# A change to a kernel

A Trainium2 kernel in raw Bass. Each change is traced through the code before it is run; then its result is given, and at the end why.

## The inputs

From the reference program:

~~~python
kernel_name = 'mk_adaln_ffn_d1_seqx_r2_b56b73'
~~~

The reference program's inputs, by name, type and shape:

~~~text
x: float32 [16, 512, 512]
fside_Bx1x1024x16_0: float32 [16, 1, 512, 16]
cond_1024: float32 [16, 512]
L0_cond_W: float32 [512, 512]
L0_cond_fc_bias: float32 [512]
L0_ffn_w_router: float32 [512, 16]
L0_ffn_b_router: float32 [16]
L0_ffn_w1: float32 [2048, 512]
L0_ffn_b1: float32 [2048]
L0_ffn_w2: float32 [512, 2048]
L0_ffn_b2: float32 [512]
~~~

## The kernel

This version passes the check below. Parts that the changes do not touch are left out, as marked.

~~~python
from contextlib import ExitStack
import concourse.bass as bass
from concourse import mybir
P = 128
NB = 16
NTOK = 512
D = 512
NE = 16
KC = D // P
TOPK = 4
ROWS = NB * NTOK
TILE = 512
FULL = (ROWS * TOPK - NE * (TILE - 1) + TILE - 1) // TILE
HALF = TILE // 2
HALVES = (ROWS * TOPK - FULL * TILE + NE * (HALF - 1)) // HALF
NTILE = FULL + (HALVES + 1) // 2
SLOTS = 4 * NB
LAG = 30
RING = 12
LRING = RING * TILE
LREG = LRING + TILE // 2
W = D + 16
RANK = 16
SUM = 256
NSUM = ROWS // SUM
ZP = 6 * RANK
ZB = ZP + 2
WARM = 48
PRE = 46
LATE = 36
MORE = 39, 43, 55
FOUR = 42
EARLY = 12
AHEAD = EARLY + 8
REST = 256
REST_TABLE = 512
PACED = SLOTS + 13
ALU = mybir.AluOpType
ACT = mybir.ActivationFunctionType
AX = mybir.AxisListType
F32 = mybir.dt.float32
F32R = mybir.dt.float32r
BF16 = mybir.dt.bfloat16
I32 = mybir.dt.int32
LOWRANK_SCALE = 1.0 / (512 * 16)
HI, LO = 0, 1
def unlocked_by(j):
    return (j + 19) // 4 - 1 if j < FULL else NB
def chunks(j):
    return 2 if j == NTILE - 1 and HALVES % 2 == 1 else 4
def experts(j):
    return 1 if j < FULL else chunks(j) // 2
def x_buffer(s):
    return s if s < 4 else s % 2
def x_in(s):
    return 16 if s < 4 else 16 * ((s - 4) // 2 + 2)
def row_buffer(b):
    return b % 3 if b < 6 else b % 2
def rows_sent(b):
    return 64 * sum(row_buffer(i) == row_buffer(b) for i in range(b + 1))
def rows_before(b):
    return max((i for i in range(b) if row_buffer(i) == row_buffer(b)), default=None)
def result_buffers():
    used, at = [], {}
# ... lines 65 to 69 left out
RESULT_BUFFER = result_buffers()
def result_buffer(j):
    return RESULT_BUFFER[j]
def results_sent(j):
    return 16 * sum(chunks(i) for i in range(j + 1) if result_buffer(i) == result_buffer(j))
def results_before(j):
    return max((i for i in range(j) if result_buffer(i) == result_buffer(j)), default=None)
def turn_counts():
    batch, tile, n, taken, bank = {}, {}, 0, [], []
# ... lines 79 to 96 left out
    bank = [n % 2 if n < first else (n - first + 2) % 3 if n < 4 * FOUR else n % 4 for n in range(count)]
    return bank, last_users(bank)
TURN_BATCH, TURN_TILE, TAKEN, TURN_BANK, TURN_USER = turn_counts()
RESULT_BANK, RESULT_USER = result_banks()
# ... lines 101 to 104 left out
def adaln_ffn(nc, xT, xrow, fvT, fuT, cond, fc, wT, wrT, br, w1T, b1T, w2T, b2R, outT):
    with ExitStack() as ctx:
        def sb(name, shape, dt):
            return ctx.enter_context(nc.sbuf_tensor(name, shape, dt))
        def sem(name):
            return ctx.enter_context(nc.semaphore(name))
        xg = nc.dram_tensor("xg", (LREG * NE, W), F32, kind="Internal").ap()
        yt = nc.dram_tensor("yt", (ROWS * TOPK, D), F32, kind="Internal").ap()
        table = nc.dram_tensor("table", (P, 8), I32, kind="Internal").ap()
        gbd = nc.dram_tensor("gbd", (NB, D), F32, kind="Internal").ap()
# ... lines 115 to 131 left out
        upper = sb("upper", [P, P], BF16)
        ones = sb("ones", [P, P], BF16)
        base = sb("base", [P, NE], BF16)
# ... lines 135 to 150 left out
        lim = sb("lim", [P, NE], F32)
        ix = sb("ix", [P, 3, 4, TOPK], I32)
        thr = sb("thr", [NE, NE], F32)
        cmp = sb("cmp", [NE, NE], F32)
        small = sb("small", [NE, 12], F32)
        tpair = sb("tpair", [NE, 2], BF16)
        tpos = sb("tpos", [NE, 1], I32)
        tval = sb("tval", [NE, 2, 4], I32)
        hval = sb("hval", [NE, 2, 4], I32)
        thalf = sb("thalf", [NE, 2], I32)
        hoff = sb("hoff", [NE, 2], F32)
        tzero = sb("tzero", [P, 2, 4], I32)
        tabi = sb("tabi", [P, 2, 2, 4], I32)
# ... lines 164 to 171 left out
        lay = [ctx.enter_context(nc.psum_tensor(f"lay{c}", [P, 512], F32)) for c in range(2)]
        trn = [ctx.enter_context(nc.psum_tensor(f"trn{c}", [P, 512], F32)) for c in range(2)]
        hid = ctx.enter_context(nc.psum_tensor("hid", [P, 512], F32))
        rps = ctx.enter_context(nc.psum_tensor("rps", [P, 512], F32))
        yps = [ctx.enter_context(nc.psum_tensor(f"yps{c}", [P, 512], F32)) for c in range(2)]
        turned = [trn[0], trn[1], lay[0]]
        second_out = [yps[0], yps[1], lay[1], rps]
        over, slot, stop8 = lexp, lsub, top
        fcr = ys[0:NE, 0, 0, :]
        gb = ys[0:NE, 0, 1, :]
        wst = gr[:, 0, :, 0:D]
        spare, ebase, cnt, fold, fnew, isnew, tover, tdif, twice, tsec, tnum, tskip = (
            small[:, n:n + 1] for n in range(12))
        lgT = fu[:, :]
        gs = stx[:, 2:4, :].rearrange("p n d -> p (n d)").rearrange("p (k t) -> p k t", k=KC)
        wls = w2l[:, 0:8, :].rearrange("p (k h) d -> p k h d", h=2)
        uw = w2l[0:ZB, 12, :]
        zs = w2l[0:ZB, 13, :]
        vw = w2l[:, 14, 0:KC * 6 * RANK].rearrange("p (k a h r) -> p k a h r", k=KC, a=3, h=2)
        w2h = xs[:, :, :, :, :].rearrange("p n k h t -> p (n k h) t")
# ... lines 192 to 201 left out
               + [grow[:, n, 2 * m:2 * m + 2, 0:D] for n in range(2) for m in range(2)]
               + [gr[:, n, 2 * m:2 * m + 2, 0:D] for n in range(2) for m in range(2)]
               + [w1f[:, 2 * m:2 * m + 2, :] for m in range(8)])
        gri = gr[:, :, :, :].bitcast(I32)
        s_w = [sem(f"s_w_{k}") for k in range(KC)]
        s_x = [sem(f"s_x_{n}") for n in range(4)]
        s_fv, s_fu, s_c, s_br, s_gb, s_ws, s_t0, s_tb, s_pad, s_b2 = (
            sem(n) for n in ("s_fv", "s_fu", "s_c", "s_br", "s_gb", "s_ws", "s_t0", "s_tb", "s_pad", "s_b2"))
        s_sc = [[sem(f"s_sc_{n}_{q}") for q in range(4)] for n in range(3)]
        s_y = [sem(f"s_y_{n}") for n in range(5)]
        s_yin = [sem(f"s_yin_{n}") for n in range(len(yin))]
        s_xr = [sem(f"s_xr_{n}") for n in range(len(xin))]
        s_out = [sem(f"s_out_{n}") for n in range(4)]
        s_last = [sem(f"s_last_{n}") for n in range(2)]
        s_gr = [sem(f"s_gr_{n}") for n in range(2)]
        g_z, g_id, g_up, g_tok, g_k, g_s, g_pace = (
            sem(n) for n in ("g_z", "g_id", "g_up", "g_tok", "g_k", "g_s", "g_pace"))
        p_z, p_w, p_r, p_lt, p_rk, p_cnt, p_pos, p_tn, p_f1, p_y = (
            sem(n) for n in ("p_z", "p_w", "p_r", "p_lt", "p_rk", "p_cnt", "p_pos", "p_tn", "p_f1", "p_y"))
        a_wh, a_xh, a_v, a_u, a_z, a_gel, a_exp, a_tn, a_hv, a_hh, a_w1, a_w2, a_p2, a_one, a_y = (
            sem(n) for n in ("a_wh", "a_xh", "a_v", "a_u", "a_z", "a_gel", "a_exp", "a_tn", "a_hv", "a_hh",
                             "a_w1", "a_w2", "a_p2", "a_one", "a_y"))
        v_c, v_gb, v_wl, v_xl, v_v, v_u, v_z, v_tn, v_id, v_lg, v_k, v_sub, v_keep, v_ms = (
            sem(n) for n in ("v_c", "v_gb", "v_wl", "v_xl", "v_v", "v_u", "v_z", "v_tn", "v_id", "v_lg",
                             "v_k", "v_sub", "v_keep", "v_ms"))
        v_sv, v_macc, v_ix, v_ta, v_tb, v_hl, v_w1, v_w2, v_p2, v_y, v_one, v_cnt, v_sum = (
            sem(n) for n in ("v_sv", "v_macc", "v_ix", "v_ta", "v_tb", "v_hl", "v_w1", "v_w2", "v_p2", "v_y", "v_one", "v_cnt", "v_sum"))
        block = ctx.enter_context(nc.Block())
        @block.sync
        def _(sp):
            def load_x(s):
                if s >= 4:
                    sp.wait_ge(v_xl, s - 3 if s < 6 else s - 1)
                sp.dma_start(stx[:, x_buffer(s), :], xT[s]).then_inc(s_x[x_buffer(s)], 16)
            def load_v(b):
                if b > 0:
                    sp.wait_ge(v_v, b)
                sp.dma_start(fv[:, :, :], fvT[b]).then_inc(s_fv, 16)
            def load_u(b):
                if b > 0:
# ... lines 242 to 249 left out
            for k in range(KC):
                sp.dma_start(wst[:, k, :], wT[k]).then_inc(s_w[k], 16)
            sp.dma_start(fu[0:ZP, :], fuT[0]).then_inc(s_fu, 16)
            load_v(1)
            sp.wait_ge(s_gb, 16)
            sp.dma_start(fu[ZP:ZB, :], gbd[0:1, :].broadcast_to([2, D])).then_inc(s_fu, 16)
            load_x(4)
            load_x(5)
            sp.wait_ge(v_c, 2)
            for dst, src in ((brc[0:NE, :], br), (wrz[:, :, 0:NE], wrT), (b1c[:, :], b1T)):
                sp.dma_start(dst, src).then_inc(s_br, 16)
            sp.wait_ge(g_z, 5)
            sp.dma_start(table, tzero[:, :, :].rearrange("p h f -> p (h f)")).then_inc(s_t0, 16)
            r = [sp.alloc_register(f"r_sp{n}") for n in range(4)]
            def load_tile(j):
                b = unlocked_by(j)
                if j >= FULL:
                    sp.wait_ge(s_tb, 16 * (NB + 2))
                    b = NB - 1
                else:
                    sp.wait_ge(s_tb, 16 * (b + 1))
                n, size = (experts(j), HALF) if j >= FULL else (1, TILE)
                at = []
                for h in range(n):
                    sp.reg_load(r[2 * (j % 2) + h], table[j:j + 1, 4 * h + 1:4 * h + 2])
                    at.append(sp.snap(r[2 * (j % 2) + h], min_val=0, max_val=LREG * NE - size))
                for i in range(b + 1):
                    if i + 3 > b or i == 5:
                        for q in range(4):
                            sp.wait_ge(s_sc[row_buffer(i)][q], rows_sent(i))
                if j >= FULL:
                    sp.wait_ge(s_pad, 16 * NE)
                if j < 2:
                    sp.wait_ge(v_wl, KC)
                else:
                    sp.wait_ge(p_tn, TURN_TILE[j - 2, 3] + 1)
                    sp.wait_ge(v_id, j - 1)
                    sp.wait_ge(v_w1, per_half(j - 2))
                for h in range(n):
                    sp.dma_start(gr[:, j % 2, size // P * h:size // P * (h + 1), :], xg[bass.DynSlice(at[h], size), :].rearrange(
                        "(p c) d -> p c d", p=P)).then_inc(s_gr[j % 2], 16)
                sp.dma_start(tabi[:, j % 2, :, :].rearrange("p h f -> p (h f)"),
                             table[j:j + 1, :].broadcast_to([P, 8])).then_inc(s_gr[j % 2], 16)
# ... lines 293 to 301 left out
            for s in range(LAG + NTILE):
# ... lines 303 to 310 left out
                if 2 <= s < 2 + NE:
                    sp.dma_start(w1f[:, s - 2, :], w1T[s - 2]).then_inc(s_ws, 16)
                    sp.dma_start(w2f[:, s - 2, :], w2T[s - 2]).then_inc(s_ws, 16)
                if LAG <= s < LAG + 3 * NE and (s - LAG) % 3 == 0:
                    e = (s - LAG) // 3
                    sp.dma_start(xg[e * LREG:e * LREG + HALF, :],
                                 xrow.rearrange("r d -> (r d)")[0:HALF * W].rearrange("(r d) -> r d", d=W)
                                 ).then_inc(s_pad, 16)
                if j in (-4, -2):
                    load_tile(j // 2 + 2)
                if 2 <= j + 2 < NTILE:
                    load_tile(j + 2)
                if s == SLOTS + 16:
                    sp.wait_ge(p_tn, TURN_BATCH[SLOTS - 1] + 1)
                    sp.wait_ge(v_ix, NB)
                    sp.wait_ge(v_p2, NE)
                    sp.wait_ge(v_w2, PRE)
                    sp.wait_ge(p_lt, NB)
                    sp.wait_ge(v_u, NB)
                    sp.dma_start(b2f[:, :], b2R).then_inc(s_b2, 16)
                if s == SLOTS + 16 + 8:
                    for n in (3, 4):
# ... lines 333 to 335 left out
            for n, j in enumerate((NTILE - 2, NTILE - 1)):
                sp.wait_ge(p_tn, TURN_TILE[j, chunks(j) - 1] + 1)
                sp.wait_ge(v_id, j + 1)
                for m in range(2):
# ... lines 340 to 373 left out
        def _(pool):
# ... lines 375 to 377 left out
            pool.memset(tzero[:, :, 0:2], 0).then_inc(g_z, 1)
            pool.memset(tzero[:, :, 2:4], HALF).then_inc(g_z, 1)
            pool.wait_ge(g_z, 5)
            pool.affine_select(out=idf[:, :], in_=idf[:, :], compare_op=ALU.not_equal, fill=1.0, base=0,
                               pattern=[[-1, P]], channel_multiplier=1).then_inc(g_id, 1)
            pool.affine_select(out=upper[:, :], in_=upper[:, :], compare_op=ALU.is_ge, fill=1.0, base=0,
                               pattern=[[-1, P]], channel_multiplier=1).then_inc(g_up, 1)
            for p, each, first in ((0, LRING, 0), (32, HALF, HALF), (64, 0, 1)):
                pool.wait_ge(g_up, 1 + p // 32)
                pool.iota(base[p:p + 1, :], [[each, NE]], base=first, channel_multiplier=0,
                          allow_small_or_imprecise_dtypes=True).then_inc(g_up, 1)
            pool.wait_ge(g_up, 4)
            pool.iota(tokid[:, :], [[TOPK * P, SLOTS]], base=0, channel_multiplier=TOPK).then_inc(g_tok, 1)
            pool.iota(thr[:, :], [[TILE, NE]], base=TILE, channel_multiplier=0,
                      allow_small_or_imprecise_dtypes=True).then_inc(g_k, 1)
            pool.iota(spare[:, :], [[0, 1]], base=96, channel_multiplier=1,
                      allow_small_or_imprecise_dtypes=True).then_inc(g_k, 1)
            pool.iota(ebase[:, :], [[0, 1]], base=HALF, channel_multiplier=LREG,
                      allow_small_or_imprecise_dtypes=True).then_inc(g_k, 1)
            for values in (tval, hval):
                pool.iota(values[:, :, 0], [[0, 2]], base=0, channel_multiplier=1).then_inc(g_k, 1)
                pool.memset(values[:, :, 1:4], 0).then_inc(g_k, 1)
            pool.iota(twice[:, :], [[0, 1]], base=2 * 96, channel_multiplier=2,
                      allow_small_or_imprecise_dtypes=True).then_inc(g_k, 1)
            pool.iota(hoff[:, :], [[HALF, 2]], base=0, channel_multiplier=0,
                      allow_small_or_imprecise_dtypes=True).then_inc(g_k, 1)
            pool.iota(lim[:, :], [[LREG, NE]], base=LREG, channel_multiplier=0,
                      allow_small_or_imprecise_dtypes=True).then_inc(g_k, 1)
            pool.iota(order[:, :], [[1, 2]], base=0, channel_multiplier=2).then_inc(g_k, 1)
            pool.memset(sumk[:, :], 0.0).then_inc(g_s, 1)
            for k in range(KC):
# ... lines 409 to 412 left out
            def rest(s, n):
                if paced[0] > 0:
                    pool.wait_ge(g_pace, paced[0])
                idle = w2l[:, NE - 1, 0:n].bitcast(F32) if s < SLOTS + 7 else rep[:, :, :].rearrange("p q e -> p (q e)")
                pool.memset(idle, 0.0).then_inc(g_pace, 1)
                paced[0] += 1
            def stop():
                pool.memset(pace[:, :], 0.0).then_inc(g_pace, 1)
                paced[0] += 1
                pool.wait_ge(g_pace, paced[0])
            def place_rows(b, q):
                pool.wait_ge(v_ix, b + 1)
                j = 4 * (b - RING + 3) - 1
                if j >= 0:
                    pool.wait_ge(s_gr[j % 2], 32 * (j // 2 + 1))
                    pool.wait_ge(s_gr[1 - j % 2], 32 * ((j - 1) // 2 + 1))
                for k in range(TOPK):
                    pool.indirect_dma_start(
                        out=xg, out_offset=bass.IndirectOffsetOnAxis(ap=ix[:, row_buffer(b), q, k:k + 1], axis=0),
                        in_=grows[row_buffer(b)][:, q, :], in_offset=None).then_inc(s_sc[row_buffer(b)][q], 16)
                    rest(4 * b + q + 7, REST)
            def place_tiles(n):
                pool.wait_ge(v_tb, n + 1)
                if n == 0:
                    pool.wait_ge(s_t0, 16)
                else:
                    pool.wait_ge(s_tb, 16 * n)
                if n < NB:
                    pool.indirect_dma_start(out=table, out_offset=bass.IndirectOffsetOnAxis(ap=tpos[:, 0:1], axis=0),
                                            in_=tval[:, :, :].rearrange("e h f -> e (h f)"),
                                            in_offset=None).then_inc(s_tb, 16)
                    rest(4 * n + 8 if n < NB - 1 else SLOTS + 5, REST_TABLE)
                    return
                for h in range(2):
                    pool.indirect_dma_start(out=table.rearrange("r (h f) -> (r h) f", h=2),
                                            out_offset=bass.IndirectOffsetOnAxis(ap=thalf[:, h:h + 1], axis=0),
                                            in_=hval[:, h, :], in_offset=None).then_inc(s_tb, 16)
                    rest(SLOTS + 8, REST)
            def send(j, c):
                if c % 2 == 0:
                    pool.wait_ge(a_y, 2 * j + c // 2 + 1)
                else:
                    pool.wait_ge(v_y, 2 * j + c // 2 + 1)
                pool.indirect_dma_start(
                    out=yt, out_offset=bass.IndirectOffsetOnAxis(ap=ids[:, j % 8, c:c + 1], axis=0),
                    in_=yss[result_buffer(j)][:, c, :], in_offset=None, bounds_check=ROWS * TOPK - 1,
                    oob_is_err=False).then_inc(s_y[result_buffer(j)], 16)
                if j + LAG + 2 < PACED:
                    rest(j + LAG + 2, REST)
                elif c == 1:
                    stop()
            for s in range(LAG + NTILE + 2):
# ... lines 465 to 468 left out
                    place_rows((s - 7) // 4, (s - 7) % 4)
                if 0 <= j < NTILE:
                    for c in range(chunks(j)):
                        send(j, c)
                if 0 <= s - 7 < SLOTS and not first:
                    place_rows((s - 7) // 4, (s - 7) % 4)
                if q == 0 and 2 <= b <= NB:
                    place_tiles(b - 2)
                if s == 4 * (NB + 1) + 1:
                    place_tiles(NB - 1)
                if s == 4 * (NB + 1) + 4:
                    place_tiles(NB)
        @block.scalar
        def _(act):
            r = [act.alloc_register(f"r_act{n}") for n in range(6)]
            def split_w(k):
                act.wait_ge(s_w[k], 16)
                act.activation(wls[:, k, HI, :], wst[:, k, :], ACT.Copy).then_inc(a_wh, 1)
            def split_x(s):
                b, q = divmod(s, 4)
                act.wait_ge(s_x[x_buffer(s)], x_in(s))
                if b >= 2:
                    act.wait_ge(p_w, 4 * (b - 1))
                act.activation(xs[:, b % 2, :, HI, q * P:(q + 1) * P],
                               stx[:, x_buffer(s), :].rearrange("p (k t) -> p k t", k=KC), ACT.Copy).then_inc(a_xh, 1)
            def split_v(b):
                act.wait_ge(s_fv, 16 * (b + 1))
                if b > 0:
                    act.wait_ge(p_z, b)
# ... lines 498 to 504 left out
            def split_z(b):
                act.wait_ge(p_z, b + 1)
                if b > 0:
                    act.wait_ge(p_w, 4 * b)
                act.activation(zs[0:ZP, :], hid[0:ZP, :], ACT.Copy, scale=LOWRANK_SCALE).then_inc(a_z, 1)
# ... lines 510 to 561 left out
            def split_w2(j, e):
                if j > 0:
                    act.wait_ge(p_y, 4 * j)
                act.activation(w2c[:, HI, :], w2f[:, bass.DynSlice(e, 1), :].rearrange("p a d -> p (a d)"),
                               ACT.Copy).then_inc(a_w2, 1)
# ... lines 567 to 647 left out
        def _(dve):
            chain = [0]
            def step(ins):
                chain[0] += 1
                ins.then_inc(v_k, 1)
                dve.wait_ge(v_k, chain[0])
# ... lines 654 to 663 left out
            def split_x(s):
                b, q = divmod(s, 4)
                cols = slice(q * P, (q + 1) * P)
                dve.wait_ge(a_xh, s + 1)
                dve.tensor_tensor(xs[:, b % 2, :, LO, cols], stx[:, x_buffer(s), :].rearrange("p (k t) -> p k t", k=KC),
                                  xs[:, b % 2, :, HI, cols].bitcast(F32), ALU.subtract).then_inc(v_xl, 1)
# ... lines 670 to 677 left out
            def split_z(b):
                dve.wait_ge(a_z, b + 1)
                dve.scalar_tensor_tensor(zs[32:64, :], hid[32:64, :], LOWRANK_SCALE, zs[32:64, :].bitcast(F32),
                                         ALU.mult, ALU.subtract).then_inc(v_z, 1)
# ... lines 682 to 711 left out
            def choose(b):
                lgs = rps[:, 256:256 + 4 * NE].rearrange("p (q e) -> p q e", q=4)
                dve.wait_ge(p_lt, b + 1)
                step(dve.tensor_reduce(lmax[:, :], lgs, AX.X, ALU.max))
                dve.tensor_tensor(lsub[:, :, :], lgs, lmax[:, :].unsqueeze(2).broadcast_to([P, 4, NE]),
                                  ALU.subtract).then_inc(v_sub, 1)
            def choose_rest(b):
                dve.wait_ge(a_exp, b + 1)
                step(dve.tensor_reduce(lsum[:, :], lexp[:, :, :], AX.X, ALU.add))
                step(dve.reciprocal(lrec[:, :], lsum[:, :]))
                step(dve.tensor_tensor(prob[:, :, 0:NE], lexp[:, :, :],
                                       lrec[:, :].unsqueeze(2).broadcast_to([P, 4, NE]), ALU.mult))
                four(lambda q: dve.max(top[:, q, :], prob[:, q, 0:NE]))
                step(dve.memset(top[:, :, TOPK:8], -1.0))
                four(lambda q: dve.match_replace(rep[:, q, :], top[:, q, :], prob[:, q, :], -2.0))
                if b > 0:
                    dve.wait_ge(p_rk, b)
                dve.tensor_scalar(keep[:, :, :], rep[:, :, 0:NE], -1.5, None, ALU.is_lt).then_inc(v_keep, 1)
                dve.wait_ge(v_keep, b + 1)
                dve.tensor_reduce(msum[:, :], keep[:, :, :].rearrange("p q e -> p e q"), AX.X,
                                  ALU.add).then_inc(v_ms, 1)
            def place(b):
                dve.wait_ge(p_rk, b + 1)
                at = rps[:, 384:384 + 4 * NE].rearrange("p (q e) -> p q e", q=4)
                if b == 0:
                    dve.wait_ge(g_k, 11)
                step(dve.tensor_tensor(over[:, :, :], at, lim[:, :].unsqueeze(1).broadcast_to([P, 4, NE]), ALU.is_gt))
                dve.scalar_tensor_tensor(slot[:, :, :], over[:, :, :], -float(LRING), at,
                                         ALU.mult, ALU.add).then_inc(v_sv, 1)
                dve.wait_ge(v_sv, b + 1)
                step(dve.tensor_tensor(slot[:, :, :], slot[:, :, :], keep[:, :, :], ALU.mult))
                dve.wait_ge(v_ms, b + 1)
                dve.tensor_tensor(macc[:, :], macc[:, :], msum[:, :], ALU.add).then_inc(v_macc, 1)
                four(lambda q: dve.max(stop8[:, q, :], slot[:, q, :]))
                if b == 0:
                    dve.wait_ge(g_tok, 1)
                if rows_before(b) is not None:
                    for q in range(4):
                        dve.wait_ge(s_sc[row_buffer(b)][q], rows_sent(rows_before(b)))
                step(dve.tensor_copy(growis[row_buffer(b)][:, :, D], tokid[:, 4 * b:4 * b + 4]))
                step(dve.tensor_scalar(growis[row_buffer(b)][:, :, D + 1:D + 4], stop8[:, :, 0:TOPK - 1], -1.0, None, ALU.add))
                dve.tensor_scalar(ix[:, row_buffer(b), :, :], stop8[:, :, 0:TOPK], -1.0, None, ALU.add).then_inc(v_ix, 1)
            def full_tiles(b):
                dve.wait_ge(p_cnt, b + 1)
                dve.tensor_copy(cnt[:, :], rps[0:NE, 450:451]).then_inc(v_cnt, 1)
                dve.wait_ge(v_cnt, b + 1)
                step(dve.tensor_scalar(cmp[:, :], thr[:, :], cnt[:, 0:1], None, ALU.is_le))
                step(dve.tensor_reduce(fnew[:, :], cmp[:, :], AX.X, ALU.add))
                step(dve.tensor_tensor(isnew[:, :], fnew[:, :], fold[:, :], ALU.subtract))
                step(dve.tensor_copy(tpair[:, 0:1], fold[:, :]))
                dve.tensor_copy(tpair[:, 1:2], isnew[:, :]).then_inc(v_ta, 1)
            def partial_tiles():
                step(dve.scalar_tensor_tensor(cnt[:, :], fold[:, :], -float(TILE), cnt[:, :], ALU.mult, ALU.add))
                step(dve.tensor_scalar(isnew[:, :], cnt[:, :], 0.5, None, ALU.is_gt))
                step(dve.tensor_scalar(tsec[:, :], cnt[:, :], HALF + 0.5, None, ALU.is_gt))
                step(dve.tensor_tensor(tnum[:, :], isnew[:, :], tsec[:, :], ALU.add))
                step(dve.tensor_scalar(tpair[:, 0:1], fold[:, :], 2.0, None, ALU.mult))
                dve.tensor_copy(tpair[:, 1:2], tnum[:, :]).then_inc(v_ta, 1)
            def list_ends(n):
                if n == 0:
                    dve.wait_ge(g_k, 11)
                elif n < NB:
                    dve.wait_ge(s_tb, 16 * n)
                step(dve.tensor_scalar(tover[:, :], fold[:, :], RING - 0.5, -float(LRING), ALU.is_gt, ALU.mult))
                step(dve.scalar_tensor_tensor(tover[:, :], fold[:, :], float(TILE), tover[:, :], ALU.mult, ALU.add))
                step(dve.tensor_tensor(tover[:, :], tover[:, :], ebase[:, :], ALU.add))
            def tile_rows(n):
                dve.wait_ge(p_pos, n + 1)
                list_ends(n)
                step(dve.tensor_tensor(tdif[:, :], rps[0:NE, 452:453], spare[:, :], ALU.subtract))
                step(dve.scalar_tensor_tensor(tpos[:, :], tdif[:, :], isnew[:, 0:1], spare[:, :], ALU.mult, ALU.add))
                step(dve.tensor_tensor(tval[:, :, 1], tover[:, 0:1].broadcast_to([NE, 2]), hoff[:, :], ALU.add))
                step(dve.tensor_scalar(tval[:, :, 3], tover[:, 0:1].broadcast_to([NE, 2]), float(TILE - 1), None, ALU.add))
                dve.tensor_copy(fold[:, :], fnew[:, :]).then_inc(v_tb, 1)
                dve.wait_ge(v_tb, n + 1)
            def half_rows():
                dve.wait_ge(p_pos, NB + 1)
                list_ends(NB)
                step(dve.tensor_tensor(tdif[:, :], rps[0:NE, 452:453], twice[:, :], ALU.subtract))
                step(dve.scalar_tensor_tensor(thalf[:, 0:1], tdif[:, :], isnew[:, 0:1], twice[:, :], ALU.mult, ALU.add))
                step(dve.scalar_tensor_tensor(tdif[:, :], tdif[:, :], tsec[:, 0:1], twice[:, :], ALU.mult, ALU.add))
                step(dve.tensor_scalar(thalf[:, 1:2], tdif[:, :], 1.0, None, ALU.add))
                step(dve.scalar_tensor_tensor(tskip[:, :], tnum[:, :], float(HALF), cnt[:, :], ALU.mult, ALU.subtract))
                step(dve.tensor_copy(hval[:, 0, 2:3], tskip[:, :]))
                step(dve.tensor_tensor(tskip[:, :], tover[:, :], tskip[:, :], ALU.subtract))
                step(dve.tensor_tensor(tover[:, :], tover[:, :], cnt[:, :], ALU.add))
                step(dve.tensor_copy(hval[:, 0, 1:2], tskip[:, :]))
                step(dve.tensor_scalar(hval[:, 0, 3:4], tskip[:, :], float(HALF - 1), None, ALU.add))
                step(dve.tensor_scalar(hval[:, 1, 1:2], tover[:, :], -float(HALF), None, ALU.add))
                dve.tensor_scalar(hval[:, 1, 3:4], tover[:, :], -1.0, None, ALU.add).then_inc(v_tb, 1)
            def split_w1(j, h):
                if j == 0:
                    dve.wait_ge(s_ws, 32 * NE)
                dve.wait_ge(s_gr[j % 2], rows_in(j))
                dve.reg_load(r[2 * (j % 3) + h], tabi[0:1, j % 2, h, 0:1])
                e = dve.snap(r[2 * (j % 3) + h], min_val=0, max_val=NE - 1)
                dve.wait_ge(a_w1, per_half(j - 1) + h + 1)
                dve.tensor_tensor(w1x[h][:, LO, :], w1f[:, bass.DynSlice(e, 1), :].rearrange("p a d -> p (a d)"),
                                  w1x[h][:, HI, :].bitcast(F32), ALU.subtract).then_inc(v_w1, 1)
                return e
            def presplit_w2(e):
                dve.wait_ge(p_w, SLOTS)
                dve.wait_ge(a_p2, e + 1)
                if e == NE - 1:
                    dve.wait_ge(g_pace, 4 * SLOTS + 4 * (SLOTS + 5 - LAG) + NB)
                dve.tensor_tensor(w2l[:, e, :], w2f[:, e, :], w2h[:, e, :].bitcast(F32), ALU.subtract).then_inc(v_p2, 1)
            def split_w2(j, e):
                dve.wait_ge(a_w2, j + 1)
                dve.tensor_tensor(w2c[:, LO, :], w2f[:, bass.DynSlice(e, 1), :].rearrange("p a d -> p (a d)"),
                                  w2c[:, HI, :].bitcast(F32), ALU.subtract).then_inc(v_w2, 1)
            def hidden(j):
                dve.wait_ge(a_hh, j + 1)
                n = chunks(j) * P
                dve.tensor_tensor(hl[:, 0:n], hv[:, 0:n], hh[:, 0:n].bitcast(F32), ALU.subtract).then_inc(v_hl, 1)
            def result(j, c):
                dve.wait_ge(p_y, 4 * j + c + 1)
                if results_before(j) is not None:
                    dve.wait_ge(s_y[result_buffer(j)], results_sent(results_before(j)))
# ... lines 830 to 891 left out
            for s in range(LAG + NTILE + 1):
                b, q = divmod(s, 4)
                j = s - LAG
                if q == 0 and 1 <= b < NB:
                    split_z(b)
                if s == KC + 1 or q == 2 and 2 <= b <= NB:
                    choose(b - 1)
                if s + 4 < SLOTS:
                    split_x(s + 4)
                if q == 1 and b + 1 < NB:
                    split_v(b + 1)
                if s == 1:
                    dve.wait_ge(s_br, 48)
                if 0 <= j - 1 < PRE:
                    split_w2(j - 1, expert[j - 1][0])
                if s == SLOTS + 3:
                    place(NB - 1)
                if 0 <= j + 1 < NTILE and j != 0:
                    take_ids(j + 1)
                if s == KC + 1 or q == 2 and 2 <= b <= NB:
                    choose_rest(b - 1)
                    if s == KC + 1:
                        place(0)
                if q == 3 and 1 <= b < NB:
                    full_tiles(b - 1)
                if q == 0 and 2 <= b <= NB:
                    tile_rows(b - 2)
                if s == 4 * (NB + 1):
                    full_tiles(NB - 1)
                if s == 4 * (NB + 1) + 1:
                    tile_rows(NB - 1)
                if s == 4 * (NB + 1) + 2:
                    partial_tiles()
                if s == 4 * (NB + 1) + 3:
                    half_rows()
                if s == KC or q == 1 and 2 <= b <= NB:
                    logits(b - 1)
                if j == 0:
                    take_ids(j + 1)
# ... lines 931 to 967 left out
        def _(pe):
# ... lines 969 to 1003 left out
            def turn_batch(s):
# ... lines 1005 to 1008 left out
                for k in range(KC):
                    last = pe.transpose(turned[TURN_BANK[n]][:, k * P:(k + 1) * P], grows[row_buffer(b)][:, q, k * P:(k + 1) * P],
                                        idf[:, :])
                last.then_inc(p_tn, 1)
            def router(s):
                b, half = divmod(s // 2, 2)
                pe.wait_ge(a_tn, TURN_BATCH[s] + 1)
                if s == 1:
                    pe.wait_ge(s_br, 48)
                if b > 0:
                    pe.wait_ge(v_sv, b)
                if b > 0 and half == 1:
                    pe.wait_ge(v_tb, b)
                for k in range(KC):
                    last = pe.matmul(rps[2 * NE * k:2 * NE * (k + 1), half * 256:(half + 1) * 256], wrz[:, k, :],
                                     gs[:, k, :], start=True, stop=True)
                last.then_inc(p_r, 1)
            def turn_logits(b):
                pe.wait_ge(v_lg, b + 1)
                pe.wait_ge(g_s, KC + 1)
                for q in range(4):
                    last = pe.matmul(rps[:, 256 + q * NE:256 + (q + 1) * NE], lgT[:, q * P:(q + 1) * P], sumk[:, :],
                                     start=True, stop=True)
                last.then_inc(p_lt, 1)
            def ranks(b):
                pe.wait_ge(v_keep, b + 1)
                pe.wait_ge(g_up, 4)
                if b > 0:
                    pe.wait_ge(v_macc, b)
                o = rps[:, 384:384 + 4 * NE].rearrange("p (q e) -> p q e", q=4)
                pe.matmul(o, upper[:, :], keep[:, :, :], start=True, stop=False)
                for q in range(3):
                    pe.matmul(o[:, q + 1:4, :], ones[:, :], keep[:, q:q + 1, :].broadcast_to([P, 3 - q, NE]),
                              start=False, stop=False)
                pe.matmul(o, ones[:, :], macc[:, :].unsqueeze(1).broadcast_to([P, 4, NE]), start=False, stop=False)
                pe.matmul(o, ones[:, :], base[:, :].unsqueeze(1).broadcast_to([P, 4, NE]),
                          start=False, stop=True).then_inc(p_rk, 1)
            def counts(b):
                pe.wait_ge(v_macc, b + 1)
                pe.matmul(rps[0:NE, 450:451], macc[:, :], ones[:, 0:1], start=True, stop=True).then_inc(p_cnt, 1)
            def positions(n):
                pe.wait_ge(v_ta, n + 1)
                if n > 0:
                    pe.wait_ge(v_tb, n)
                pe.matmul(rps[0:NE, 452:453], ones[0:NE, 0:NE], tpair[:, 0:1], start=True, stop=False)
                pe.matmul(rps[0:NE, 452:453], upper[0:NE, 0:NE], tpair[:, 1:2], start=False,
                          stop=True).then_inc(p_pos, 1)
            r = [pe.alloc_register(f"r_pe{n}") for n in range(6)]
            expert = {}
            def turn_tile(j, c):
                if c == 0:
                    pe.wait_ge(s_gr[j % 2], rows_in(j))
                    if j >= PRE:
                        expert[j] = []
                        for h in range(experts(j)):
                            pe.reg_load(r[2 * (j % 3) + h], tabi[0:1, j % 2, h, 0:1])
                            expert[j].append(pe.snap(r[2 * (j % 3) + h], min_val=0, max_val=NE - 1))
                n = TURN_TILE[j, c]
                if TURN_BANK[n] == 2:
                    pe.wait_ge(a_gel, SLOTS)
                wait_taken(n)
                for k in range(KC):
                    last = pe.transpose(turned[TURN_BANK[n]][:, k * P:(k + 1) * P], gr[:, j % 2, c, k * P:(k + 1) * P],
                                        idf[:, :])
                last.then_inc(p_tn, 1)
# ... lines 1074 to 1121 left out
            for s in range(LAG + NTILE + 1):
# ... lines 1123 to 1155 left out
                    counts(NB - 1)
                if s == 4 * (NB + 1):
                    positions(NB - 1)
                if s == 4 * (NB + 1) + 2:
                    positions(NB)
                if q == 1 and 2 <= b <= NB:
                    turn_logits(b - 1)
                if q == 2 and 2 <= b <= NB:
                    ranks(b - 1)
def kernel(**inputs):
    import numpy as _np
    import concourse.bacc as _bacc
    from concourse import mybir as _mybir
    from concourse.bass_utils import run_bass_kernel_spmd as _run
    a = {k: _np.asarray(v) for k, v in inputs.items()}
    def lay(v):
        return _np.ascontiguousarray(v)
    f = a["fside_Bx1x1024x16_0"][:, 0]
    arrays = {
        "xT": lay(a["x"].reshape(64, 128, 4, 128).transpose(0, 3, 2, 1).reshape(64, 128, 512)),
        "xrow": lay(a["x"].reshape(8192, 512)),
        "fvT": lay(f.reshape(16, 4, 128, 16).transpose(0, 2, 1, 3)),
        "fuT": lay(_np.broadcast_to(f.transpose(0, 2, 1)[:, None], (16, 6, 16, 512)).reshape(16, 96, 512)),
        "cond": lay(a["cond_1024"].reshape(16, 512)),
        "fc": lay(_np.broadcast_to(a["L0_cond_fc_bias"].reshape(1, 512), (16, 512))),
        "wT": lay(a["L0_cond_W"].transpose(1, 0).reshape(4, 128, 512)),
        "wrT": lay(a["L0_ffn_w_router"].reshape(4, 128, 16).transpose(1, 0, 2)),
        "br": lay(a["L0_ffn_b_router"].reshape(16, 1)),
        "w1T": lay(a["L0_ffn_w1"].reshape(16, 128, 4, 128).transpose(0, 3, 2, 1).reshape(16, 128, 512)),
        "b1T": lay(a["L0_ffn_b1"].reshape(16, 128).transpose(1, 0)),
        "w2T": lay(a["L0_ffn_w2"].transpose(1, 0).reshape(16, 128, 512)),
        "b2R": lay(_np.broadcast_to(a["L0_ffn_b2"].reshape(1, 512), (128, 512))),
    }
    nc = _bacc.Bacc("TRN2", target_bir_lowering=False, num_devices=1, dynamic_dma_scratch_size=2048)
    args = [nc.dram_tensor(n, v.shape, _mybir.dt.from_np(v.dtype), kind="ExternalInput").ap()
            for n, v in arrays.items()]
    args.append(nc.dram_tensor("outT", (8192, 512), _mybir.dt.float32, kind="ExternalOutput").ap())
    adaln_ffn(nc, *args)
    r = _run(nc, [arrays], core_ids=[0])
    return _np.ascontiguousarray(r.results[0]["outT"].reshape(16, 512, 512))
~~~

## The check

Each version is built for the chip and then run in the instruction-level simulator with its race detector on. The run must end, and the outputs must be finite and agree with the reference within bounds. A version can fail by a data race, a semaphore race, a deadlock, NaN or inf, wrong values, a read of memory that it has not written, or a refusal by the build. The simulator fills memory that was never written with NaN and refuses most reads of bytes that still belong to an earlier tile. The race detector takes semaphore waits and drains, with what follows from them, as order. Queue order serves between TensorE's matmuls and transposes, except in the row-tile case below; on another engine it does not order a compute instruction's write after an earlier compute instruction's read, whatever the distance. It also counts as data races, when nothing orders them, two engines on one PSUM bank and 32-partition quadrant, reads included; two matmuls from different row tiles of one tiling mode into one bank and quadrant; and two Pool instructions in which different Q7 cores both read or both write the same 16 partitions, the cores being counted from each operand's start partition. A wait on an engine's compute instruction covers its earlier compute instructions. Most reads of SBUF or PSUM bytes last written under another tensor's name are refused, padding included.

## Change 1, to the kernel above

~~~diff
--- before.py
+++ after.py
@@ -33,7 +33,6 @@
 EARLY = 12
 AHEAD = EARLY + 8
 REST = 256
-REST_TABLE = 512
 PACED = SLOTS + 13
 ALU = mybir.AluOpType
 ACT = mybir.ActivationFunctionType
@@ -154,7 +153,7 @@
         cmp = sb("cmp", [NE, NE], F32)
         small = sb("small", [NE, 12], F32)
         tpair = sb("tpair", [NE, 2], BF16)
-        tpos = sb("tpos", [NE, 1], I32)
+        tbase = sb("tbase", [NE, 1], I32)
         tval = sb("tval", [NE, 2, 4], I32)
         hval = sb("hval", [NE, 2, 4], I32)
         thalf = sb("thalf", [NE, 2], I32)
@@ -180,8 +179,9 @@
         fcr = ys[0:NE, 0, 0, :]
         gb = ys[0:NE, 0, 1, :]
         wst = gr[:, 0, :, 0:D]
-        spare, ebase, cnt, fold, fnew, isnew, tover, tdif, twice, tsec, tnum, tskip = (
+        _, ebase, cnt, fold, fnew, isnew, tover, tdif, twice, tsec, tnum, tskip = (
             small[:, n:n + 1] for n in range(12))
+        onehot = cmp[:, 0:NE // 2].bitcast(BF16)
         lgT = fu[:, :]
         gs = stx[:, 2:4, :].rearrange("p n d -> p (n d)").rearrange("p (k t) -> p k t", k=KC)
         wls = w2l[:, 0:8, :].rearrange("p (k h) d -> p k h d", h=2)
@@ -205,8 +205,8 @@
         gri = gr[:, :, :, :].bitcast(I32)
         s_w = [sem(f"s_w_{k}") for k in range(KC)]
         s_x = [sem(f"s_x_{n}") for n in range(4)]
-        s_fv, s_fu, s_c, s_br, s_gb, s_ws, s_t0, s_tb, s_pad, s_b2 = (
-            sem(n) for n in ("s_fv", "s_fu", "s_c", "s_br", "s_gb", "s_ws", "s_t0", "s_tb", "s_pad", "s_b2"))
+        s_fv, s_fu, s_c, s_br, s_gb, s_ws, s_t0, s_tb, s_pad, s_b2, s_th = (
+            sem(n) for n in ("s_fv", "s_fu", "s_c", "s_br", "s_gb", "s_ws", "s_t0", "s_tb", "s_pad", "s_b2", "s_th"))
         s_sc = [[sem(f"s_sc_{n}_{q}") for q in range(4)] for n in range(3)]
         s_y = [sem(f"s_y_{n}") for n in range(5)]
         s_yin = [sem(f"s_yin_{n}") for n in range(len(yin))]
@@ -216,16 +216,16 @@
         s_gr = [sem(f"s_gr_{n}") for n in range(2)]
         g_z, g_id, g_up, g_tok, g_k, g_s, g_pace = (
             sem(n) for n in ("g_z", "g_id", "g_up", "g_tok", "g_k", "g_s", "g_pace"))
-        p_z, p_w, p_r, p_lt, p_rk, p_cnt, p_pos, p_tn, p_f1, p_y = (
-            sem(n) for n in ("p_z", "p_w", "p_r", "p_lt", "p_rk", "p_cnt", "p_pos", "p_tn", "p_f1", "p_y"))
+        p_z, p_w, p_r, p_lt, p_rk, p_cnt, p_pos, p_tn, p_f1, p_y, p_tab = (
+            sem(n) for n in ("p_z", "p_w", "p_r", "p_lt", "p_rk", "p_cnt", "p_pos", "p_tn", "p_f1", "p_y", "p_tab"))
         a_wh, a_xh, a_v, a_u, a_z, a_gel, a_exp, a_tn, a_hv, a_hh, a_w1, a_w2, a_p2, a_one, a_y = (
             sem(n) for n in ("a_wh", "a_xh", "a_v", "a_u", "a_z", "a_gel", "a_exp", "a_tn", "a_hv", "a_hh",
                              "a_w1", "a_w2", "a_p2", "a_one", "a_y"))
         v_c, v_gb, v_wl, v_xl, v_v, v_u, v_z, v_tn, v_id, v_lg, v_k, v_sub, v_keep, v_ms = (
             sem(n) for n in ("v_c", "v_gb", "v_wl", "v_xl", "v_v", "v_u", "v_z", "v_tn", "v_id", "v_lg",
                              "v_k", "v_sub", "v_keep", "v_ms"))
-        v_sv, v_macc, v_ix, v_ta, v_tb, v_hl, v_w1, v_w2, v_p2, v_y, v_one, v_cnt, v_sum = (
-            sem(n) for n in ("v_sv", "v_macc", "v_ix", "v_ta", "v_tb", "v_hl", "v_w1", "v_w2", "v_p2", "v_y", "v_one", "v_cnt", "v_sum"))
+        v_sv, v_macc, v_ix, v_ta, v_tb, v_hl, v_w1, v_w2, v_p2, v_y, v_one, v_cnt, v_sum, v_tab = (
+            sem(n) for n in ("v_sv", "v_macc", "v_ix", "v_ta", "v_tb", "v_hl", "v_w1", "v_w2", "v_p2", "v_y", "v_one", "v_cnt", "v_sum", "v_tab"))
         block = ctx.enter_context(nc.Block())
         @block.sync
         def _(sp):
@@ -261,10 +261,20 @@
             sp.wait_ge(g_z, 5)
             sp.dma_start(table, tzero[:, :, :].rearrange("p h f -> p (h f)")).then_inc(s_t0, 16)
             r = [sp.alloc_register(f"r_sp{n}") for n in range(4)]
+            r_tab = sp.alloc_register("r_tab")
+            def store_tiles(n):
+                sp.wait_ge(v_tab, n + 1)
+                if n == 0:
+                    sp.wait_ge(s_t0, 16)
+                else:
+                    sp.wait_ge(s_tb, 16 * n)
+                sp.reg_load(r_tab, tbase[0:1, 0:1])
+                at = sp.snap(r_tab, min_val=0, max_val=P - NE)
+                sp.dma_start(table[bass.DynSlice(at, NE), :], tval[:, :, :].rearrange("e h f -> e (h f)")).then_inc(s_tb, 16)
             def load_tile(j):
                 b = unlocked_by(j)
                 if j >= FULL:
-                    sp.wait_ge(s_tb, 16 * (NB + 2))
+                    sp.wait_ge(s_th, 32)
                     b = NB - 1
                 else:
                     sp.wait_ge(s_tb, 16 * (b + 1))
@@ -320,6 +330,8 @@
                     load_tile(j // 2 + 2)
                 if 2 <= j + 2 < NTILE:
                     load_tile(j + 2)
+                if q == 2 and 2 <= b <= NB + 1:
+                    store_tiles(b - 2)
                 if s == SLOTS + 16:
                     sp.wait_ge(p_tn, TURN_BATCH[SLOTS - 1] + 1)
                     sp.wait_ge(v_ix, NB)
@@ -390,8 +402,6 @@
             pool.iota(tokid[:, :], [[TOPK * P, SLOTS]], base=0, channel_multiplier=TOPK).then_inc(g_tok, 1)
             pool.iota(thr[:, :], [[TILE, NE]], base=TILE, channel_multiplier=0,
                       allow_small_or_imprecise_dtypes=True).then_inc(g_k, 1)
-            pool.iota(spare[:, :], [[0, 1]], base=96, channel_multiplier=1,
-                      allow_small_or_imprecise_dtypes=True).then_inc(g_k, 1)
             pool.iota(ebase[:, :], [[0, 1]], base=HALF, channel_multiplier=LREG,
                       allow_small_or_imprecise_dtypes=True).then_inc(g_k, 1)
             for values in (tval, hval):
@@ -431,22 +441,13 @@
                         out=xg, out_offset=bass.IndirectOffsetOnAxis(ap=ix[:, row_buffer(b), q, k:k + 1], axis=0),
                         in_=grows[row_buffer(b)][:, q, :], in_offset=None).then_inc(s_sc[row_buffer(b)][q], 16)
                     rest(4 * b + q + 7, REST)
-            def place_tiles(n):
-                pool.wait_ge(v_tb, n + 1)
-                if n == 0:
-                    pool.wait_ge(s_t0, 16)
-                else:
-                    pool.wait_ge(s_tb, 16 * n)
-                if n < NB:
-                    pool.indirect_dma_start(out=table, out_offset=bass.IndirectOffsetOnAxis(ap=tpos[:, 0:1], axis=0),
-                                            in_=tval[:, :, :].rearrange("e h f -> e (h f)"),
-                                            in_offset=None).then_inc(s_tb, 16)
-                    rest(4 * n + 8 if n < NB - 1 else SLOTS + 5, REST_TABLE)
-                    return
+            def place_halves():
+                pool.wait_ge(v_tb, NB + 1)
+                pool.wait_ge(s_tb, 16 * NB)
                 for h in range(2):
                     pool.indirect_dma_start(out=table.rearrange("r (h f) -> (r h) f", h=2),
                                             out_offset=bass.IndirectOffsetOnAxis(ap=thalf[:, h:h + 1], axis=0),
-                                            in_=hval[:, h, :], in_offset=None).then_inc(s_tb, 16)
+                                            in_=hval[:, h, :], in_offset=None).then_inc(s_th, 16)
                     rest(SLOTS + 8, REST)
             def send(j, c):
                 if c % 2 == 0:
@@ -472,12 +473,8 @@
                         send(j, c)
                 if 0 <= s - 7 < SLOTS and not first:
                     place_rows((s - 7) // 4, (s - 7) % 4)
-                if q == 0 and 2 <= b <= NB:
-                    place_tiles(b - 2)
-                if s == 4 * (NB + 1) + 1:
-                    place_tiles(NB - 1)
                 if s == 4 * (NB + 1) + 4:
-                    place_tiles(NB)
+                    place_halves()
         @block.scalar
         def _(act):
             r = [act.alloc_register(f"r_act{n}") for n in range(6)]
@@ -734,7 +731,7 @@
                 dve.wait_ge(p_rk, b + 1)
                 at = rps[:, 384:384 + 4 * NE].rearrange("p (q e) -> p q e", q=4)
                 if b == 0:
-                    dve.wait_ge(g_k, 11)
+                    dve.wait_ge(g_k, 10)
                 step(dve.tensor_tensor(over[:, :, :], at, lim[:, :].unsqueeze(1).broadcast_to([P, 4, NE]), ALU.is_gt))
                 dve.scalar_tensor_tensor(slot[:, :, :], over[:, :, :], -float(LRING), at,
                                          ALU.mult, ALU.add).then_inc(v_sv, 1)
@@ -755,38 +752,58 @@
                 dve.wait_ge(p_cnt, b + 1)
                 dve.tensor_copy(cnt[:, :], rps[0:NE, 450:451]).then_inc(v_cnt, 1)
                 dve.wait_ge(v_cnt, b + 1)
+                if b > 0:
+                    dve.wait_ge(p_tab, b)
                 step(dve.tensor_scalar(cmp[:, :], thr[:, :], cnt[:, 0:1], None, ALU.is_le))
                 step(dve.tensor_reduce(fnew[:, :], cmp[:, :], AX.X, ALU.add))
                 step(dve.tensor_tensor(isnew[:, :], fnew[:, :], fold[:, :], ALU.subtract))
                 step(dve.tensor_copy(tpair[:, 0:1], fold[:, :]))
                 dve.tensor_copy(tpair[:, 1:2], isnew[:, :]).then_inc(v_ta, 1)
             def partial_tiles():
+                dve.wait_ge(p_tab, NB)
                 step(dve.scalar_tensor_tensor(cnt[:, :], fold[:, :], -float(TILE), cnt[:, :], ALU.mult, ALU.add))
                 step(dve.tensor_scalar(isnew[:, :], cnt[:, :], 0.5, None, ALU.is_gt))
                 step(dve.tensor_scalar(tsec[:, :], cnt[:, :], HALF + 0.5, None, ALU.is_gt))
                 step(dve.tensor_tensor(tnum[:, :], isnew[:, :], tsec[:, :], ALU.add))
                 step(dve.tensor_scalar(tpair[:, 0:1], fold[:, :], 2.0, None, ALU.mult))
                 dve.tensor_copy(tpair[:, 1:2], tnum[:, :]).then_inc(v_ta, 1)
-            def list_ends(n):
-                if n == 0:
-                    dve.wait_ge(g_k, 11)
-                elif n < NB:
-                    dve.wait_ge(s_tb, 16 * n)
+            def list_ends():
                 step(dve.tensor_scalar(tover[:, :], fold[:, :], RING - 0.5, -float(LRING), ALU.is_gt, ALU.mult))
                 step(dve.scalar_tensor_tensor(tover[:, :], fold[:, :], float(TILE), tover[:, :], ALU.mult, ALU.add))
                 step(dve.tensor_tensor(tover[:, :], tover[:, :], ebase[:, :], ALU.add))
             def tile_rows(n):
                 dve.wait_ge(p_pos, n + 1)
-                list_ends(n)
-                step(dve.tensor_tensor(tdif[:, :], rps[0:NE, 452:453], spare[:, :], ALU.subtract))
-                step(dve.scalar_tensor_tensor(tpos[:, :], tdif[:, :], isnew[:, 0:1], spare[:, :], ALU.mult, ALU.add))
-                step(dve.tensor_tensor(tval[:, :, 1], tover[:, 0:1].broadcast_to([NE, 2]), hoff[:, :], ALU.add))
-                step(dve.tensor_scalar(tval[:, :, 3], tover[:, 0:1].broadcast_to([NE, 2]), float(TILE - 1), None, ALU.add))
+                if n == 0:
+                    dve.wait_ge(g_k, 10)
+                else:
+                    dve.wait_ge(s_tb, 16 * n)
+                chain[0] += 1
+                dve.tensor_copy(tbase[:, :], rps[0:NE, 452:453]).then_inc(v_k, 1)
+                chain[0] += 1
+                dve.tensor_copy(tpair[:, 0:1], hval[:, 0, 0:1]).then_inc(v_k, 1)
+                chain[0] += 1
+                dve.tensor_scalar(tover[:, :], fold[:, :], RING - 0.5, -float(RING), ALU.is_gt, ALU.mult).then_inc(v_k, 1)
+                step(dve.tensor_scalar(tdif[:, :], rps[0:NE, 453:454], float(TILE), float(TILE), ALU.mult, ALU.add))
+                chain[0] += 1
+                dve.scalar_tensor_tensor(onehot, thr[:, :], tdif[:, 0:1], isnew[:, 0:1].broadcast_to([NE, NE]),
+                                         ALU.is_equal, ALU.mult).then_inc(v_k, 1)
+                step(dve.tensor_tensor(tpair[:, 1:2], tover[:, :], fold[:, :], ALU.add))
                 dve.tensor_copy(fold[:, :], fnew[:, :]).then_inc(v_tb, 1)
                 dve.wait_ge(v_tb, n + 1)
+            def tile_values(n):
+                dve.wait_ge(p_tab, n + 1)
+                chain[0] += 1
+                dve.tensor_copy(tval[:, :, 0], rps[0:NE, 454:455].broadcast_to([NE, 2])).then_inc(v_k, 1)
+                step(dve.tensor_scalar(tover[:, :], rps[0:NE, 455:456], float(TILE), float(HALF), ALU.mult, ALU.add))
+                step(dve.scalar_tensor_tensor(tover[:, :], rps[0:NE, 454:455], float(LREG), tover[:, :], ALU.mult, ALU.add))
+                chain[0] += 1
+                dve.tensor_tensor(tval[:, :, 1], tover[:, 0:1].broadcast_to([NE, 2]), hoff[:, :], ALU.add).then_inc(v_k, 1)
+                dve.wait_ge(v_k, chain[0])
+                dve.tensor_scalar(tval[:, :, 3], tover[:, 0:1].broadcast_to([NE, 2]), float(TILE - 1), None,
+                                  ALU.add).then_inc(v_tab, 1)
             def half_rows():
                 dve.wait_ge(p_pos, NB + 1)
-                list_ends(NB)
+                list_ends()
                 step(dve.tensor_tensor(tdif[:, :], rps[0:NE, 452:453], twice[:, :], ALU.subtract))
                 step(dve.scalar_tensor_tensor(thalf[:, 0:1], tdif[:, :], isnew[:, 0:1], twice[:, :], ALU.mult, ALU.add))
                 step(dve.scalar_tensor_tensor(tdif[:, :], tdif[:, :], tsec[:, 0:1], twice[:, :], ALU.mult, ALU.add))
@@ -813,7 +830,7 @@
                 dve.wait_ge(p_w, SLOTS)
                 dve.wait_ge(a_p2, e + 1)
                 if e == NE - 1:
-                    dve.wait_ge(g_pace, 4 * SLOTS + 4 * (SLOTS + 5 - LAG) + NB)
+                    dve.wait_ge(g_pace, 4 * SLOTS + 4 * (SLOTS + 5 - LAG))
                 dve.tensor_tensor(w2l[:, e, :], w2f[:, e, :], w2h[:, e, :].bitcast(F32), ALU.subtract).then_inc(v_p2, 1)
             def split_w2(j, e):
                 dve.wait_ge(a_w2, j + 1)
@@ -896,6 +913,8 @@
                     split_z(b)
                 if s == KC + 1 or q == 2 and 2 <= b <= NB:
                     choose(b - 1)
+                if q == 2 and 2 <= b <= NB:
+                    tile_values(b - 2)
                 if s + 4 < SLOTS:
                     split_x(s + 4)
                 if q == 1 and b + 1 < NB:
@@ -921,6 +940,7 @@
                 if s == 4 * (NB + 1) + 1:
                     tile_rows(NB - 1)
                 if s == 4 * (NB + 1) + 2:
+                    tile_values(NB - 1)
                     partial_tiles()
                 if s == 4 * (NB + 1) + 3:
                     half_rows()
@@ -1019,6 +1039,8 @@
                     pe.wait_ge(v_sv, b)
                 if b > 0 and half == 1:
                     pe.wait_ge(v_tb, b)
+                if b > 1 and half == 1:
+                    pe.wait_ge(v_tab, b - 1)
                 for k in range(KC):
                     last = pe.matmul(rps[2 * NE * k:2 * NE * (k + 1), half * 256:(half + 1) * 256], wrz[:, k, :],
                                      gs[:, k, :], start=True, stop=True)
@@ -1050,9 +1072,18 @@
                 pe.wait_ge(v_ta, n + 1)
                 if n > 0:
                     pe.wait_ge(v_tb, n)
-                pe.matmul(rps[0:NE, 452:453], ones[0:NE, 0:NE], tpair[:, 0:1], start=True, stop=False)
-                pe.matmul(rps[0:NE, 452:453], upper[0:NE, 0:NE], tpair[:, 1:2], start=False,
+                last = n == NB
+                o = 452 if last else 453
+                pe.matmul(rps[0:NE, 452:453], ones[0:NE, 0:NE], tpair[:, 0:1], start=True, stop=not last)
+                pe.matmul(rps[0:NE, o:o + 1], upper[0:NE, 0:NE], tpair[:, 1:2], start=not last,
                           stop=True).then_inc(p_pos, 1)
+            def tile_list(n):
+                pe.wait_ge(v_tb, n + 1)
+                if n > 0:
+                    pe.wait_ge(v_tab, n)
+                if n < NB - 1:
+                    pe.wait_ge(v_lg, n + 2)
+                pe.matmul(rps[0:NE, 454:456], onehot, tpair[:, :], start=True, stop=True).then_inc(p_tab, 1)
             r = [pe.alloc_register(f"r_pe{n}") for n in range(6)]
             expert = {}
             def turn_tile(j, c):
@@ -1159,7 +1190,10 @@
                 if s == 4 * (NB + 1) + 2:
                     positions(NB)
                 if q == 1 and 2 <= b <= NB:
+                    tile_list(b - 2)
                     turn_logits(b - 1)
+                if s == 4 * (NB + 1) + 1:
+                    tile_list(NB - 1)
                 if q == 2 and 2 <= b <= NB:
                     ranks(b - 1)
 def kernel(**inputs):
~~~

### Trace

1. Hunks in order.
- `REST_TABLE`, `tpos`, `spare` and its iota go; `tbase` [16,1] I32 and `onehot` (bf16 view of `cmp[:, 0:8]`) come; semaphores `s_th`, `p_tab`, `v_tab`.
- SP: `store_tiles(n)` loads `tbase`, writes 16 `table` rows, increments `s_tb`; called at q==2, b=2..17; half tiles wait `s_th` 32.
- Pool: `place_tiles` becomes `place_halves`.
- DVE: `g_k` 11→10; `p_tab` waits; new `tile_rows`, `tile_values`; `g_pace` target loses NB.
- PE: `router` waits `v_tab`; `positions` splits over columns 452/453; `tile_list` writes `rps[0:16, 454:456]`.

2. Counts. `g_k` increments left: thr, ebase, 2+2, twice, hoff, lim, order = 10. `g_pace`: the sixteen removed `rest` calls all had s<71 and equal the NB dropped. `s_tb` now has one DMA in flight at a time (`sp.wait_ge(s_tb, 16 * n)`), ending at 256; the two halves use `s_th`, waited only at 32.

3. Schedule. DVE: `tile_rows(n)` at s=4n+8, `tile_values(n)` at 4n+10, `full_tiles(n+1)` at 4n+11; for n=15 at 69, 70. PE: `tile_list(n)` at 4n+9, before `turn_logits(n+1)`; n=15 at 69. SP: `store_tiles(n)` at 4n+10.

4. Cycle through SP? FULL = (32768−8176+511)//512 = 49. With j=s−30, `load_tile(j+2)` at s=j'+28 for tile j'. Tile 2 at s=30 needs `unlocked_by`=4, `s_tb`≥80: store 4 issued at s=26. Tile 5 at s=33 needs b=5, store 5 at s=30. Tile 4 at s=32: 23//4−1=4. Tile 48 at s=76: b=15, store at 70. Tile 0 at s=26 (j=−4): b=19//4−1=3, store 3 at s=22. Tile 1 at s=28: b=4, store at 26. Generally tile 4m+1 needs store m+4 at 4m+26 ≤ 4m+29. SP never waits on its own later store.

5. Does `store_tiles(n)` block loads DVE needs first? It waits `v_tab` n+1, from DVE s=4n+10, which follows `split_x` up to 4n+13. The SP calls of `load_x` sit in left-out lines 303 to 310; `load_x(s)` waits `v_xl` s−1, and 4, 5 are preloaded, so their position cannot be fixed from the print. DVE `tile_rows(n)` at 4n+8 waits store n−1 (SP 4n+6), which follows `load_tile(4n−22)`; that waits `v_id`, `v_w1` for tile 4n−24, taken by DVE about s=4n+5, and `s_sc` of batch n−2 or so, placed by Pool by s≈4n+2. All earlier; no cycle printed.

6. PE waits. `tile_list(n)` waits `v_lg` n+2: `logits(n+1)` runs at DVE s=4n+9, and `turn_logits(n+1)` right after waits the same value. For n=15 `v_tab`≥15 came at DVE s=66. `router` half 1 of batch b waits `tile_values(b-2)` at DVE s=4b+2, which needs `tile_list(b-2)` at PE 4b+1 and `choose(b-1)`. `logits(b)` is at 4b+5, so the router half 1 is due by then; its call is left out. Consistent.

7. PSUM bank `rps`, PE write `tile_list(n)` against DVE reads. Earlier reads: `tile_rows(n)` covered by `v_tb` n+1; `logits(n+1)` by `v_lg`; `tile_values(n-1)` by `v_tab`; `place(n)` precedes `v_tb`? It sits in left-out lines for middle batches; the earlier `full_tiles(n)` needs `p_cnt`, after `v_macc`, so its `at` reads precede `tile_rows(n)` on DVE. Later reads: `choose(n+1)` waits `p_lt` n+2, from `turn_logits` after `tile_list`. For n=15, `place(15)` ran at 67, before `tile_rows(15)`.

8. New DVE reads in `tile_values(n)` (454:456) against later PE writes. Next on PE: `ranks(n+1)` at 4n+10 waits `v_keep` n+2, from `choose_rest(n+1)`, after `tile_values(n)` on DVE; closed. `turn_logits(n+1)` follows `tile_list(n)` directly: `tile_values(n)` waits only `p_tab`, but `choose(n+1)` before it at q==2 waits `p_lt` n+2. Closed for n≤14. Router half 0 of batch n+2 (columns 0:256, same bank) waits `v_sv` b = `place(n+1)`, after `choose_rest(n+1)`; closed. For n=15: `positions(16)` waits `v_ta` 17 from `partial_tiles`, after `tile_values(15)`. PE order in the loop: `tile_list(15)` at 69, `positions(16)` at 70. Closed.

9. `start=True` twice in `positions`: the Trainium skill ("PSUM — Partial Sum Buffer") says a first matmul clears bits, not data, so column 452 survives the write to 453. Both groups are single matmuls. Does either interrupt `ranks`? That group is issued contiguously.

10. SBUF hazards. `tpair[:,0:1]` rewritten in `tile_rows(n)` after `p_pos` n+1. `full_tiles(n+1)` rewrites `cmp`, `tpair` after `p_tab` n+1; `partial_tiles` after `p_tab` 16. `onehot` write against the `tensor_reduce` read of `cmp`: `step` waits `v_k`. `onehot` is a view of `cmp`, same tensor name. `tover` write in `tile_rows(n)` against its last read in `tile_values(n-1)` (increments `v_tab` only): DVE waits `s_tb` 16n, following SP's `v_tab` wait. In `half_rows`, `list_ends` writes `tover` after `tile_values(15)`'s last read; `partial_tiles` steps wait on later DVE instructions, which cover earlier ones. `tile_values` writes `tover` after its read in a `step`. `fold` copy follows a `step` covering both readers. `isnew` read by `onehot`, covered by that same step. `tdif` step precedes `onehot`.

11. `tbase`: SP's `reg_load` precedes the DMA, whose address depends on it; DVE rewrites after `s_tb` 16n. The write is covered by `v_tab`. `tval` rewritten in `tile_values(n)`, after the `s_tb` wait in `tile_rows(n)`. `tval[:, :, 2]` stays 0 from Pool.

12. DRAM `table`. Store n writes rows base..base+15 with base = tiles completed before batch n, junk rows included. Could it overwrite a row being read? Reads of row j happen after store `unlocked_by(j)`; later stores begin at a base above j provided j is complete by then, as the passing kernel requires for values. After batch b the completed count ≥ (2048(b+1)−16·511)/512; b=3 gives ≥0.03→1, so row 0 is covered; tile 4m+1 at b=m+4: ≥4m+4.03→4m+5. Later bases exceed j. Dynamic ranges are disjoint. Tiles ≥49 wait `s_th`, after `s_tb` 256. Base ≤ 64 < 112.

13. Junk rows. Old unfilled rows held `tzero`: expert 0, start 0, skip HALF. Now rows beyond the last real tile of store 15 get expert 0, start HALF (+hoff), skip 0, last 767. `place_halves` fills half-rows from 2·Σfold on; how many? NTILE = 49+(HALVES+1)//2; HALVES=(32768−25088+4080)//256=45, NTILE=72. With Σfold=T≈56, partial rows 4096; halves used ≤ about 16+16=32 worst, typically ~24, reaching row ~68. Rows ~68..71 stay unfilled, and store 15 with base ≈52 to 56 covers up to row 67..71. Store 15's base is the count before batch 15, about 60−8=52, covering to row 67. Halves typically: 16 experts with remainder uniform, half above 256: ~24 half-rows, ending row ~68. Each half covers ≤256 rows, so halves ≥ (32768−512T)/256 = 128−2T, end ≥ row 64; slack adds ~8 halves, giving ~68. Borderline: an unfilled half in rows ≤ base+15 would have skip 0 and resend 256 of expert 0's ring rows 256..767 as real ones.

14. Harm of such a junk tile: those rows hold genuine expert-0 rows with their token ids, run with expert 0. Ring holds 6144 rows, expert 0 about 2048, so no wrap. The results equal those already in `yt`; if the id is derived as in a real tile (`take_ids` left out), the duplicates write identical values. Two `send` DMAs to the same `yt` row are unordered across result buffers only if close; tile for rows 256..767 was sent long before and its `s_y` was awaited by later `result` calls. Benign by the print for one such tile.

15. Legality: `onehot` and `tpair` both bf16, small integers exact; `scalar_tensor_tensor` reads one PSUM tensor; SBUF inputs all start at partition 0. `tpair[:,1]`=fold mod 12, `thr[e,i]`=512(i+1) matches prefix i.

16. No printed fault is certain. The riskiest access is the junk rows of `store_tiles(15)` and the `tile_values` read of `rps`, closed by `dve.wait_ge(p_lt, b + 1)` and `v_keep`. Unseen call positions leave some deadlock risk. A pass is expected.

Verdict before the run: it passes the check (chance of passing: 66 in 100).

### Result

The version passed the check. It also gave the right result on a Trainium2 chip.

## Why change 1 passed

A near version failed with a data race:

~~~text
PsumBankConflict: PSUM bank conflict (core 0): DVE READ(rps) and the earlier PE WRITE(rps) both use PSUM bank 5, partitions 0-31, and nothing orders them: the earlier instruction is PE instruction #272 and engine DVE is only synchronized with PE instructions through #271.
Prior Instruction I-15607 :  PE Matmult wait:S[v_tb]>=1 out=[dt.float32@rps_set+454:[[512, 16], [1, 2]]] in=[dt.bfloat16@tpair_set:[[2, 16], [1, 2]], dt.bfloat16@cmp_set:[[32, 16], [1, 16]]] start_tensor_calc=True stop_tensor_calc=True tile_size=(32, 32) tile_position=(0, 0)  update:S[p_tab]++1
[cut]
~~~

From that version to this one (the hunks that bear on the fault; 5 others are left out):

~~~diff
--- before.py
+++ after.py
@@ -1082,4 +1082,6 @@
                 if n > 0:
                     pe.wait_ge(v_tab, n)
+                if n < NB - 1:
+                    pe.wait_ge(v_lg, n + 2)
                 pe.matmul(rps[0:NE, 454:456], onehot, tpair[:, :], start=True, stop=True).then_inc(p_tab, 1)
             r = [pe.alloc_register(f"r_pe{n}") for n in range(6)]
@@ -1189,7 +1191,8 @@
                     positions(NB)
                 if q == 1 and 2 <= b <= NB:
+                    tile_list(b - 2)
                     turn_logits(b - 1)
-                if q == 1 and 2 <= b <= NB + 1:
-                    tile_list(b - 2)
+                if s == 4 * (NB + 1) + 1:
+                    tile_list(NB - 1)
                 if q == 2 and 2 <= b <= NB:
                     ranks(b - 1)
~~~

The exposed place is the new TensorE write `rps[0:NE, 454:456]` in `tile_list`, which shares a bank and quadrant with VectorE's reads of `rps`. The Trainium skill ("PSUM — Partial Sum Buffer") says two engines on one bank and 32-partition quadrant collide even at disjoint columns. The message applies the same rule.

The message names the write: `rps_set+454` with `S[v_tb]>=1`, which is `tile_list(0)`, PE #272. DVE was synchronized only through #271. In the near version `tile_list(b - 2)` followed `turn_logits(b - 1)`. So #271 is likely the matmul that increments `p_lt`, and the reader is likely `choose(1)`, whose wait `dve.wait_ge(p_lt, b + 1)` stopped one instruction short.

Here `tile_list(b - 2)` is issued before `turn_logits(b - 1)`. A wait on an engine's compute instruction covers its earlier compute instructions, so the same `p_lt` wait now covers the write.

The move takes `tile_list` out from behind the `v_lg` wait in `turn_logits`. The added `pe.wait_ge(v_lg, n + 2)` restores that order against `logits(n + 1)`, whose body is left out; a version without this wait is not run. For n=15 no `choose` follows, and `tile_values(15)` waits `p_tab` itself.

The trace in hindsight. Step 7 decided it: "`choose(n+1)` waits `p_lt` n+2, from `turn_logits` after `tile_list`", together with the `v_lg` wait. Step 16 ranked the `tile_values` read and the junk rows as riskiest, while the near version broke at the `tile_list` write.

Step 3's "`full_tiles(n+1)` at 4n+11" is false for n=14: `full_tiles(15)` runs at s=68, not 67.

Steps 5, 6 and 7 leaned on left-out call positions, and the run ending settles the deadlock doubt. Steps 13 and 14 guessed the tile counts and rested on left-out `take_ids`. The correct result settles the junk rows for these inputs only, and does not show whether one was loaded as a tile.

To carry over. When a matmul is added into a PSUM bank and quadrant that VectorE already reads at other columns, check that what each later read waits for covers this matmul, as a wait on this matmul or on a later TensorE compute instruction does. If the matmul is moved earlier, check which waits it no longer stands behind.
